# A change to a kernel

A Trainium2 kernel in raw Bass. Each change is traced through the code before it is run; then its result is given, and at the end why.

## The inputs

The reference program's inputs, by name, type and shape:

~~~text
x: float32 [12500, 64]
src: int32 [200000]
dst: int32 [200000]
edge_attr_32: float32 [200000, 32]
edge_weight: float32 [200000]
edge_weight_n2: float32 [200000]
L0_gnn_Wf1: float32 [160, 64]
L0_gnn_bf1: float32 [64]
L0_gnn_Ws1: float32 [160, 64]
L0_gnn_bs1: float32 [64]
L0_gnn_gw1: float32 [64]
L0_gnn_gb1: float32 [64]
L0_gnn_gm1: float32 [64]
L0_gnn_Wf2: float32 [160, 64]
L0_gnn_bf2: float32 [64]
L0_gnn_Ws2: float32 [160, 64]
L0_gnn_bs2: float32 [64]
L0_gnn_gw2: float32 [64]
L0_gnn_gb2: float32 [64]
L0_gnn_gm2: float32 [64]
L1_gnn_W: float32 [64, 64]
L1_gnn_b: float32 [64]
L1_gnn_deg_coeff: float32 [2]
L1_gnn_coeff_param: float32 [3]
L1_gnn_scale_param: float32 [1]
~~~

## The kernel

This version passes the check below. Parts that the changes do not touch are left out, as marked.

~~~python
from contextlib import ExitStack
import numpy as np
import concourse.bass as bass
from concourse import mybir
P = 128
N, E, D, DA = 12500, 200000, 64, 32
TILES = 4
COLS = TILES * P
NT = -(-N // P)
NP = NT * P
GROUPS = 2 * (-(-E // (4 * COLS)))
PAIRS = GROUPS // 2
NB = 4
TRIPS = GROUPS // NB
HALF = GROUPS * COLS
EP = 2 * HALF
SLOTS = 2 * TILES
CH = 7
CHUNKS = NT // CH
# ... lines 20 to 25 stand in the diff
CLASSES = 4
CB = CLASSES * NT
RW = D + 3
WEIGHT_AT, NORM_AT, ROW_AT = D, D + 1, D + 2
PARTS = 4
PART = 2 * P
UNIT = PARTS * PART
NU = 8
UNITS = -(-(EP // PART + NT) // (PARTS * NU)) * NU
# ... lines 35 to 43 left out
CLEARS = EP // P * D // ZI
# ... lines 45 to 48 left out
assert GROUPS % NB == 0 and NT % (2 * CH) == 0 and SEARCH * SEARCH == EP and N > (P - 1) * NT
# ... lines 50 to 55 left out
I32 = mybir.dt.int32
BF16 = mybir.dt.bfloat16
ds = bass.ds
class Steps:
    def __init__(self, engine, sem):
        self.engine, self.sem, self.total, self.k, self.at = engine, sem, 0, 0, 0
    def begin(self, trip=0, per=0):
        self.at, self.k = self.total + trip * per, 0
    def end(self, trips=1, per=None):
        assert per is None or per == self.k, (per, self.k)
        self.total += trips * self.k
        self.at, self.k = self.total, 0
    def then(self, instruction):
        self.need(self.put(instruction))
    def put(self, instruction):
        self.k += 1
        instruction.then_inc(self.sem, 1)
# ... lines 73 to 79 stand in the diff
            return ctx.enter_context(nc.sbuf_tensor(name, shape, dt))
        def psum(name, shape):
            return ctx.enter_context(nc.psum_tensor(name, shape, F32))
        def sem(name):
            return ctx.enter_context(nc.semaphore(name))
        def two(name):
            return [sem(f"{name}_{i}") for i in range(2)]
# ... lines 87 to 90 left out
        inj_d = dram("first_edge_rows", [EP + NP, D])
        sums_d = dram("running_sums", [EP + 1, D])
        ahead_d = dram("rows_gathered_ahead", [PAIRS * P, D])
        same_d = dram("same_dst", [EP], BF16)
# ... lines 95 to 97 left out
        inj_groups = inj_d[0:EP].rearrange("(g p r) f -> g p (r f)", p=P, r=SLOTS)
        sums_groups = sums_d[0:EP].rearrange("(g p r) f -> g p (r f)", p=P, r=SLOTS)
# ... lines 100 to 105 left out
        before = sb("before", [P, P])
        zeros = sb("zeros", [P, ZW])
        node_id_i = sb("node_id_i", [P, NT + 1], I32)
        node_id = sb("node_id", [P, NT + 1])
        drop_i = sb("drop_i", [P, NT], I32)
        drop = sb("drop", [P, NT])
        lane = sb("lane", [P, P])
        part_i = sb("part_i", [P, IDS], I32)
# ... lines 114 to 126 left out
        last_idx = sb("last_idx", [P, NT], I32)
        first_idx = sb("first_idx", [P, NT], I32)
        seam = sb("seam", [P, NT])
        seam_idx = sb("seam_idx", [P, 1], I32)
        weight = sb("weight", [P, GROUPS * SLOTS])
        src_idx = sb("src_idx", [P, GROUPS * SLOTS], I32)
        H = sb("H", [P, NT * D])
        X = sb("X", [P, NT * D])
        stage = sb("stage", [P, 2, CW])
        agg = sb("agg", [P, 2, CW])
        z = agg
        tmp = sb("tmp", [P, CW])
        total = sb("total", [P, CW])
        stat = sb("stat", [P, 8, D])
        small = sb("small", [P, 2, 5, CH])
        seam_get = sb("seam_get", [P, D])
        seam_row = sb("seam_row", [P, D])
        inj = sb("inj", [P, NB, SLOTS * D])
        same = sb("same", [P, NB, COLS], BF16)
        attr = sb("attr", [2 * DA + 1, NB, COLS])
        bucket_at = attr[0:1].rearrange("p b c -> p (b c)")[:, 0:2 * UNITS * PARTS].bitcast(I32).rearrange(
            "p (k n) -> p k n", k=2)
        G = sb("G", [P, NB, SLOTS * D])
        xd_t = sb("xd_t", [P, 2, COLS])
        arena = sb("arena", [P, 16800])
        def carve():
            at = [0]
            def tile(*shape, dt=F32):
                n = int(np.prod(shape))
                view = arena[:, at[0]:at[0] + n]
                at[0] += n
                if dt != F32:
                    view = view.bitcast(dt)
                names = "abc"[:len(shape)]
                sizes = dict(zip(names[1:], shape[1:]))
                return view.rearrange(f"p ({' '.join(names)}) -> p {' '.join(names)}", **sizes) if len(shape) > 1 else view
            return tile
# ... lines 164 to 176 stand in the diff
        gv = tile(2, 2, COLS)
        sum_t = tile(2, COLS)
        sums = tile(2, SLOTS * D)
        x2_t = tile(2, CH * P)[0:D + 1]
        hot = tile(NB, SLOTS * NT // 2).rearrange("p b c -> p (b c)").bitcast(BF16).rearrange("p (b c) -> p b c", b=NB)
        prefix = tile(5, NT)
        base = tile(CLASSES, NT)
# ... lines 184 to 194 left out
        rows = [t.rearrange("p (q c) -> p q c", q=PARTS) for t in (
            *(whole[:].rearrange("p b c -> p (b c)")[:, k * 2 * TILES * RW:(k + 1) * 2 * TILES * RW]
              for whole in (inj, G) for k in range(3)), tile(2 * TILES * RW), tile(2 * TILES * RW))]
        onehot_t = tile(2, SLOTS, P)
        w_msg = tile(2, SLOTS, D)
        prod = tile(SLOTS, D)
        dots = tile(8, SLOTS)
        put_idx = sb("put_idx", [P, NB, SLOTS], I32)
        ps_two = psum("ps_two", [P, 2, COLS])
        ps_inj, ps_g = ps_two[:, 0], ps_two[:, 1]
# ... lines 205 to 210 stand in the diff
        s_search = sem("search_inputs_loaded")
        s_edges = sem("edge_scalars_loaded")
        s_srcs = sem("src_loaded")
        s_weights = sem("weights_loaded")
        s_zeros = sem("zeros_set")
        s_tiles = sem("weight_tiles_zeroed")
        s_pool = sem("pool_constants")
        s_cleared = two("first_edge_rows_cleared")
        s_bclr = sem("bucket_rows_cleared")
        s_zero_row = sem("zero_row_cleared")
        s_same_set = sem("same_set")
        s_same = sem("same_stored")
        s_dve = sem("dve_steps")
        s_act = sem("act_steps")
# ... lines 225 to 234 stand in the diff
        s_stage = sem("stage_ready")
        s_scat = two("node_columns_scattered")
        s_table = two("chunk_stored")
        s_aggd = sem("agg_added")
        s_lasts = sem("last_edges_ready")
        s_agg = two("agg_gathered")
# ... lines 241 to 267 left out
        s_out_st = two("result_stored")
        s_ahead = two("gathered_ahead")
        s_ahead_st = two("ahead_stored")
        s_ahead_in = two("ahead_loaded")
# ... lines 272 to 315 left out
        def done(rnd, h, buf, back=0):
            return h * NB + (rnd * GROUPS + buf + 1 + NB - back)
        def cdone(rnd, h, buf, back=0):
            return h * 2 + (rnd * CHUNKS + buf + 1 + NB - back)
        def scattered(rnd, h):
            return h * (16 * CH) + 16 * CH * (rnd * CP + 1)
        def put_done(engine, rnd, h, buf):
            if rnd or not at_start(h):
                engine.wait_ge(s_scat[buf], scattered(rnd, h) - 16 * CH)
        def tabled(rnd, h, back=0):
            return h * 16 + 16 * (rnd * CP + 2 - back)
        def stored(rnd, h, buf, back=0):
# ... lines 328 to 335 left out
        def udone(h, buf, back=0):
# ... lines 337 to 346 left out
        def chunk(h, buf):
            return ds(h * (2 * CW) + buf * CW, CW)
        def ccols(h, buf):
            return ds(h * (2 * CH) + buf * CH, CH)
        halves = [slice(k * (NT // 2) * D, (k + 1) * (NT // 2) * D) for k in range(2)]
# ... lines 352 to 355 left out
        def across(ap, n):
            return ap.unsqueeze(1).to_broadcast([P, n, ap.shape[1]])
        def along(ap, n):
            return ap.unsqueeze(2).to_broadcast([P, ap.shape[1], n])
        def turned(ap, j):
            return ap.rearrange("p (q j) -> p q j", j=TILES)[:, :, j]
        def pipeline(engine, *stages, steps=None, per=0, n=NB, trips=TRIPS, peel=0):
            def step(i, buf):
                for stage_, lag in stages:
                    h = i + (buf - lag) // n
                    if not isinstance(h, int) or 0 <= h < trips:
                        stage_(h, (buf - lag) % n)
            lags = [lag for _, lag in stages]
            head, tail = max(1, -(-max(lags) // n)) + peel, trips + min(0, *lags) // n
            if steps:
                steps.begin()
            for k in range(n * head):
                step(k // n, k % n)
            if steps:
                steps.end()
            with engine.Fori(head, tail) as i:
                if steps:
                    steps.begin(i - head, per)
                for buf in range(n):
                    step(i, buf)
            if steps:
                steps.end(tail - head, per)
                steps.begin()
            for k in range(n * tail, n * trips + max(lags)):
                step(k // n, k % n)
            if steps:
                steps.end()
        block = ctx.enter_context(nc.Block())
        @block.sync
        def _(sp):
# ... lines 391 to 397 stand in the diff
            load(H[:], nodes(x), s_nodes)
            load(dst_i, dst_e, s_edges)
            load(weight[:], adj_e, s_edges)
            load(deg, deg_e, s_edges)
            load(seam_idx[:], seam_dst.to_broadcast([P, 1]), s_edges)
            load(coef_in[:, 0:2], deg_coeff.to_broadcast([P, 2]), s_edges)
            load(coef_in[:, 2:5], coeff_param.to_broadcast([P, 3]), s_edges)
            load(coef_in[:, 5:6], scale_param.to_broadcast([P, 1]), s_edges)
            with sp.Fori(0, CP) as i:
                for buf in range(2):
                    sp.wait_ge(s_ahead[buf], i * (16 * CH) + 16 * CH)
                    load(ahead_pairs[:, ccols(i, buf)], by_node(agg[:, buf]), s_ahead_st[buf])
            for buf in range(2):
                sp.wait_ge(s_ahead_st[buf], 16 * (CP + 1))
            sp.wait_ge(s_same_set, 1)
            load(same_d.rearrange("(p c) -> p c", p=P), same_all, s_same)
            sp.wait_ge(s_tiles, 1)
            for layer, (Wf, bf, Ws, bs, gw, gb, gm) in enumerate(conv):
                for k, (w, bias) in enumerate(((Wf, bf), (Ws, bs))):
                    for s in range(2):
                        o = slice(s * D, (s + 1) * D)
                        load(w_dst[o, layer, k, o], w[0:D, :], s_weights)
                        load(w_src[o, layer, k, o], w[D:2 * D, :], s_weights)
                        load(w_attr[s * DA:(s + 1) * DA, layer, k, o], w[2 * D:, :], s_weights)
                        load(w_attr[2 * DA:2 * DA + 1, layer, k, o], bias, s_weights)
                for k, v in enumerate((gw, gb, gm)):
                    load(norm_w[:, layer, k, :], v.to_broadcast([P, D]), s_weights)
            load(w_lin[0:D, :], W, s_weights)
            load(w_lin[D:D + 1, :], b, s_weights)
            sp.wait_ge(s_same, 16)
            for layer in range(3):
                for buf in range(2):
                    sp.wait_ge(s_scat[buf], scattered(layer, CP - 1))
                sp.wait_ge(s_sget, 16 * (layer + 1))
                load(inj_d[1:2, :], seam_get[0:1, :], s_sput)
                sp.wait_ge(s_sput, 16 * (layer + 1))
                def load_rows(h, buf):
                    sp.wait_ge(s_injt, done(layer, h, buf, NB))
                    load(inj[:, buf], inj_groups[ds(h * NB + buf, 1)].rearrange("a p c -> p (a c)"), s_load[buf])
                def load_flags(h, buf):
                    sp.wait_ge(s_scan if layer == 2 else s_sumt, done(layer, h, buf, NB))
                    for half in range(2):
                        load(same[half * D:(half + 1) * D, buf],
# ... lines 441 to 457 left out
                if layer == 2:
                    pipeline(sp, (load_rows, -2), (load_flags, -1))
# ... lines 460 to 462 left out
                pipeline(sp, (load_rows, -2), (load_ahead, -2), (load_attr, -1), (load_flags, -1), (store_sums, 4))
                for buf in range(2):
                    sp.wait_ge(s_stored[buf], stored(layer, TRIPS - 1, 2))
                load(seam_row[:], sums_d[EP - 2:EP - 1, :].to_broadcast([P, D]), s_seam)
                table_out = nodes((h_d, wh_d)[layer])
                with sp.Fori(0, CP) as i:
                    for buf in range(2):
                        sp.wait_ge(s_stage, cdone(layer + 1, i, buf))
                        load(table_out[:, chunk(i, buf)], stage[:, buf], s_table[buf])
                if layer == 0:
                    sp.wait_ge(s_hcopy, cdone(0, CP - 1, 1))
                    for at in (PADS_FROM, PADS_FROM + PAD_HALF):
                        load(H[P - 1:P, at:at + PAD_HALF], zeros[0:1, 0:PAD_HALF], s_pads)
            for buf in range(NB):
                sp.wait_ge(s_added[buf], 16 * SLOTS * TRIPS)
            def load_unit(h, buf):
                if not at_start(h):
                    sp.wait_ge(s_wm, udone(h, buf, NU))
                load(rows[buf], bucket_units[ds(h * NU + buf, 1)].rearrange("u p q c -> p (u q) c"), s_unit[buf])
            pipeline(sp, (load_unit, 0), n=NU, trips=UTRIPS)
            with sp.Fori(0, CP) as i:
                for buf in range(2):
                    sp.wait_ge(s_result, cdone(0, i, buf))
                    load(nodes(out)[:, chunk(i, buf)], H[:, chunk(i, buf)], s_out_st[buf])
            for buf in range(2):
                sp.wait_ge(s_out_st[buf], 16 * (CP + 1))
        @block.gpsimd
        def _(pool):
            pool.memset(ident[:], 0.0).then_inc(s_pool, 1)
            pool.memset(before[:], 1.0).then_inc(s_pool, 1)
            pool.wait_ge(s_pool, 2)
            pool.affine_select(out=ident[:], in_=ident[:], compare_op=ALU.not_equal, fill=1.0, base=0,
                               pattern=[[-1, P]], channel_multiplier=1).then_inc(s_pool, 1)
            pool.affine_select(out=before[:], in_=before[:], compare_op=ALU.is_gt, fill=0.0, base=0,
                               pattern=[[-1, P]], channel_multiplier=1).then_inc(s_pool, 1)
            pool.iota(node_id_i[:], pattern=[[1, NT + 1]], base=0, channel_multiplier=NT).then_inc(s_pool, 1)
# ... lines 499 to 504 stand in the diff
            def src_of(g, k):
                return src_idx[:, g * SLOTS + k:g * SLOTS + k + 1]
            def gather(out_, table_in, index, s):
                pool.indirect_dma_start(out_, None, table_in, bass.IndirectOffsetOnAxis(ap=index, axis=0)).then_inc(s, 16)
            def gather_ahead(begin, end):
                for i in range(begin, end):
                    for buf in range(2):
                        wait(s_ahead_st[buf], i * 16 + 16)
                        for c in range(CH):
# ... lines 514 to 547 stand in the diff
                        pool.wait_ge(s_table[buf], tabled(layer - 1, CP - 1))
                else:
                    pool.wait_ge(s_edges, 16 * 7)
                if layer:
                    pool.wait_ge(s_sput, 16 * layer)
                gather(seam_get[:], table_in, seam_idx[:], s_sget)
                def gather_group(g, first=0, to=SLOTS):
                    h, buf = g // NB, g % NB
                    if first == 0:
                        wait(s_gt, done(layer, h, buf, NB))
                    for k in range(first, to):
                        if layer < AHEAD and buf % 2 and k == SLOTS - 1:
                            continue
                        gather(G[:, buf, k * D:(k + 1) * D], table_in, src_of(g, k), s_gath[buf])
                def scatter_group(g):
                    h, buf = g // NB, g % NB
                    wait(s_pidx, done(0, h, buf))
                    wait(s_norm, done(0, h, buf))
                    wait(s_put, done(0, h, buf))
# ... lines 567 to 579 left out
                for buf in range(2):
                    pool.wait_ge(s_stored[buf], stored(layer, TRIPS - 1, 2))
                for k in range(CHUNKS):
                    wait(s_aggd, cdone(layer, k // 2, k % 2, 2))
                    for c in range(CH):
                        gather(agg[:, k % 2, c * D:(c + 1) * D], sums_d, last_idx[:, k * CH + c:k * CH + c + 1],
# ... lines 586 to 592 stand in the diff
                pe.wait_ge(s_scan, done(layer, h, buf, 1))
                for j in range(TILES):
                    mm = pe.transpose(turned(ps_inj, j), inj[:, buf, j * P:(j + 1) * P], ident[:])
                mm.then_inc(s_injt, 1)
            for layer in range(2):
                def turn_rows(h, buf):
# ... lines 599 to 603 left out
                    for j in range(TILES):
                        mm = pe.transpose(turned(ps_g, j), G[:, buf, j * P:(j + 1) * P], ident[:])
                    mm.then_inc(s_gt, 1)
                def products(h, buf):
                    pe.wait_ge(s_sumt, done(layer, h, buf, 2))
                    pe.wait_ge(s_attr[buf], loaded(16, layer, h))
                    for k in range(2):
                        pe.matmul(ps_gv[:, buf % 2, k], w_attr[:, layer, k], attr[:, buf], start=True, stop=False)
                    pe.wait_ge(s_xs, done(layer, h, buf))
                    for k in range(2):
                        pe.matmul(ps_gv[:, buf % 2, k], w_src[:, layer, k], xs_t[:, buf % 2], start=False, stop=False)
                    pe.wait_ge(s_scan, done(layer, h, buf))
                    for k in range(2):
                        mm = pe.matmul(ps_gv[:, buf % 2, k], w_dst[:, layer, k], xd_t[:, buf % 2], start=False, stop=True)
                    mm.then_inc(s_gates, 1)
                def turn_sums(h, buf):
                    pe.wait_ge(s_sumt, done(layer, h, buf))
                    pe.wait_ge(s_sums, done(layer, h, buf, 1))
                    for j in range(TILES):
                        mm = pe.transpose(ps_out[:, j * P:(j + 1) * P], turned(sum_t[:, buf % 2], j), ident[:])
                    mm.then_inc(s_turned, 1)
                def count(h, buf):
                    pe.wait_ge(s_hot, done(0, h, buf))
                    for k in range(2):
                        mm = pe.matmul(ps_pos[:, 0:CB], ones_b[:], hot[:, buf, k * CB:(k + 1) * CB],
                                       start=at_start(h) and buf + k == 0,
                                       stop=isinstance(h, int) and (h, buf, k) == (TRIPS - 1, NB - 1, 1))
                    mm.then_inc(s_counted, 1)
                pipeline(pe, (turn_rows, 0), (products, 1), (turn_sums, 3), *([(count, 2)] if layer == 0 else []))
                pe.wait_ge(s_part, 2 * layer + 1)
                pe.matmul(ps_out[:, 0:CW], ones[:], total[:], start=True, stop=True).then_inc(s_tot, 1)
                pe.wait_ge(s_part, 2 * layer + 2)
                pe.matmul(ps_out[:, 0:D], ones[:], stat[:, 2], start=True, stop=True).then_inc(s_tot, 1)
            with pe.Fori(0, CP) as i:
                for buf in range(2):
                    pe.wait_ge(s_z, cdone(0, i, buf))
                    pe.wait_ge(s_ztc, cdone(0, i, buf, 1))
                    pe.sem_inc(s_petick, 1)
                    for c in range(CH):
                        mm = pe.transpose(ps_gv[0:D, 0, c // TILES, c % TILES * P:(c % TILES + 1) * P],
                                          z[:, buf, c * D:(c + 1) * D], ident[:])
                    mm.then_inc(s_zt, 1)
                    pe.wait_ge(s_ztc, cdone(0, i, buf))
                    pe.wait_ge(s_whc, cdone(0, i, buf, 1))
                    for c in range(CH):
                        mm = pe.matmul(ps_out[:, c * D:(c + 1) * D], x2_t[:, buf, c * P:(c + 1) * P], w_lin[:],
                                       start=True, stop=True)
                    mm.then_inc(s_wh, 1)
            pe.wait_ge(s_prefix, 1)
            pe.wait_ge(s_stage, cdone(2, CP - 1, 1))
            pe.wait_ge(s_whc, cdone(0, CP - 1, 1))
            for c in range(IDS):
                to = (ps_out, ps_pos)[c // TILES]
                mm = pe.transpose(to[:, c % TILES * P:(c % TILES + 1) * P], part_bucket[:, c:c + 1].to_broadcast([P, P]),
                                  ident[:])
            mm.then_inc(s_bxs, 1)
            def turn_first(h, buf):
                turn_inj(2, h, buf)
            def count_group(h, buf):
                pe.wait_ge(s_hot, done(1, h, buf))
                pe.wait_ge(s_reached, done(0, h, buf, 1))
                for k in range(2):
                    mm = pe.matmul(ps_counts[buf % 2][:, 0:CB], ones_b[:], hot[:, buf, k * CB:(k + 1) * CB],
                                   start=k == 0, stop=k == 1)
                mm.then_inc(s_counted, 1)
            def turn_back(h, buf):
                pe.wait_ge(s_scan, done(2, h, buf))
                pe.wait_ge(s_sq, done(0, h, buf, 1))
                for j in range(TILES):
                    mm = pe.transpose(ps_g[:, j * P:(j + 1) * P], turned(xd_t[:, buf % 2], j), ident[:])
                mm.then_inc(s_wt, 1)
            def rank(h, buf):
# ... lines 676 to 678 left out
                for k in range(2):
                    pe.wait_ge(s_ranked[k], done(0, h, buf, 2))
                    to = ps_ranks[buf % 2][k][:, 0:CB]
# ... lines 682 to 689 left out
            def turn_marks(h, buf):
                pe.wait_ge(s_onehot, udone(h, buf))
                pe.wait_ge(s_atc, udone(h, buf, 2))
                for k in range(SLOTS):
                    mm = pe.transpose(turned_ps[:, buf % 2, k], onehot[:, buf % NB, k], ident[:])
                mm.then_inc(s_att, 1)
            buckets = []
            wh_flat = wh_rows.rearrange("p t f -> p (t f)")
            def pick(h, buf):
# ... lines 699 to 707 left out
                for k in range(SLOTS):
                    col = k % TILES * (D + 1)
                    mm = pe.matmul(ps_two[:, k // TILES, col:col + D + 1], onehot_t[:, buf % 2, k],
                                   wh_flat[:, ds(buckets[PARTS * (buf % 2) + k // 2], D + 1)], start=True, stop=True)
                mm.then_inc(s_wr, 1)
            def sum_unit(h, buf):
                pe.wait_ge(s_wm, udone(h, buf))
                pe.wait_ge(s_hadd, udone(h, buf, 2))
                for k in range(SLOTS):
                    mm = pe.matmul(summed[buf % 2][:, k // 2], onehot[:, buf % NB, k], w_msg[:, buf % 2, k],
                                   start=k % 2 == 0, stop=k % 2 == 1)
                mm.then_inc(s_outs, 1)
# ... lines 720 to 723 left out
        def _(act):
# ... lines 725 to 736 left out
            act.dma_start(sums_d[EP:EP + 1, :], zeros[0:1, 0:D]).then_inc(s_zero_row, 16)
            def wait(s, value):
                act.wait_ge(s, value)
                act.sem_inc(s_atick, 1)
# ... lines 741 to 748 left out
            for layer in range(2):
                def copy_rows(h, buf):
                    act.wait_ge(s_gt, done(layer, h, buf))
                    act.wait_ge(s_gates, done(layer, h, buf, 2))
                    nc.scalar.copy(xs_t[:, buf % 2], ps_g).then_inc(s_xs, 1)
# ... lines 754 to 762 left out
                def copy_sums(h, buf):
                    act.wait_ge(s_turned, done(layer, h, buf))
                    act.wait_ge(s_stored[buf % 2], stored(layer, h, buf, 1))
                    nc.scalar.copy(sums[:, buf % 2], ps_out[:]).then_inc(s_sums, 1)
                def clear_part(k):
                    act.dma_start(bucket_parts[:, ds(k * ZB, ZB)], zeros[:, 0:ZB]).then_inc(s_bclr, 16)
# ... lines 769 to 780 left out
                if layer == 0:
                    with act.Fori(0, CP) as i:
                        for buf in range(2):
                            wait(s_stage, cdone(1, i, buf))
                            nc.scalar.copy(H[:, chunk(i, buf)], stage[:, buf]).then_inc(s_hcopy, 1)
                    continue
                with act.Fori(0, CP) as i:
                    for buf in range(2):
                        act.wait_ge(s_lnv, cdone(0, i, buf))
                        nc.scalar.activation(small[:, buf, 2], small[:, buf, 2], ACT.Sqrt).then_inc(s_lnr, 1)
                        wait(s_z, cdone(0, i, buf))
                        nc.scalar.copy(H[:, chunk(i, buf)], z[:, buf]).then_inc(s_hcopy, 1)
                        act.wait_ge(s_zt, cdone(0, i, buf))
                        act.wait_ge(s_wh, cdone(0, i, buf, 2))
# ... lines 795 to 797 left out
                        act.wait_ge(s_wh, cdone(0, i, buf))
                        put_done(act, 2, i, buf)
                        act.wait_ge(s_table[buf], tabled(1, i, 1))
                        nc.scalar.copy(stage[:, buf], ps_out[:, 0:CW]).then_inc(s_stage, 1)
                        nc.scalar.copy(wh_rows[:, ccols(i, buf), 0:D], by_node(ps_out[:, 0:CW])).then_inc(s_whc, 1)
            def fill_put(h, buf):
# ... lines 804 to 808 left out
                nc.scalar.activation(sq[:, buf % 2], ps_g, ACT.Square).then_inc(s_sq, 1)
# ... lines 810 to 813 left out
            nc.scalar.activation(by_node(X[:]), wh_rows[:, :, 0:D], ACT.Square).then_inc(s_whsq, 1)
            def make_marks(h, buf):
                act.wait_ge(s_unit[buf], h * 16 + 16)
                act.wait_ge(s_outs, udone(h, buf, NB))
                row_now = rows[buf].rearrange("p q (j f) -> p (q j) f", f=RW)[:, :, ROW_AT]
# ... lines 819 to 823 left out
            def copy_marks(h, buf):
                act.wait_ge(s_att, udone(h, buf))
                act.wait_ge(s_wr, udone(h, buf, 2))
                nc.scalar.copy(onehot_t[:, buf % 2].rearrange("p k e -> p (k e)"),
                               ps_gv[:, buf % 2].rearrange("p k c -> p (k c)")).then_inc(s_atc, 1)
# ... lines 829 to 834 left out
            steps.end()
            copy_marks(0, 0)
            pipeline(act, (copy_marks, -1), (roots, 0), (make_marks, -3), steps=steps, per=NU, n=NU, trips=UTRIPS)
            def square_centred(h, buf):
                act.wait_ge(s_mid, cdone(0, h, buf))
                act.wait_ge(s_lnv, cdone(1, h, buf, 2))
                nc.scalar.activation(agg[:, buf], H[:, chunk(h, buf)], ACT.Square).then_inc(s_midsq, 1)
            def final_roots(h, buf):
                act.wait_ge(s_lnv, cdone(1, h, buf))
                nc.scalar.activation(small[:, buf, 2], small[:, buf, 2], ACT.Sqrt).then_inc(s_lnr, 1)
            pipeline(act, (square_centred, 0), (final_roots, 1), n=2, trips=CP)
        @block.vector
        def _(dve):
# ... lines 848 to 851 left out
            for s in by_two:
                dve.sem_inc(s, NB)
            for pair in by_sp:
                for s in pair:
                    dve.sem_inc(s, 16)
            for t in (w_dst, w_src):
                v.memset(t[:], 0.0)
            v.memset(w_attr[:], 0.0).then_inc(s_tiles, 1)
# ... lines 860 to 895 stand in the diff
                    (first, now), (first, ds(h * (2 * CH) + buf * CH + 1, CH)), (valid, now), (row, now),
                    (first_idx, now)))
                then(v.tensor_tensor(ok, e, f, ALU.is_gt))
                then(v.scalar_tensor_tensor(ok, node_id[:, now], float(N), ok, ALU.is_lt, ALU.mult))
                then(v.tensor_scalar(r, f, float(HALF), float(EP - 1), ALU.is_ge, ALU.mult))
                then(v.scalar_tensor_tensor(r, f, 2.0, r, ALU.mult, ALU.subtract))
# ... lines 902 to 920 stand in the diff
            then(v.scalar_tensor_tensor(row, row, float(EP + 2), valid, ALU.subtract, ALU.mult))
            then(v.tensor_scalar(last_idx[:], row, float(EP), None, ALU.add))
            dve.sem_inc(s_lasts, 1)
            then(v.tensor_scalar(seam[:], f, float(HALF), None, ALU.is_lt))
            then(v.scalar_tensor_tensor(seam[:], e, float(HALF), seam[:], ALU.is_gt, ALU.mult))
            dve.wait_ge(s_edges, 16 * 7)
# ... lines 927 to 929 left out
            then(v.tensor_reduce(coef[:, 4:5], coef_in[:, 2:5], AX.X, ALU.max))
            then(v.tensor_scalar(coef[:, 0:3], coef_in[:, 2:5], coef[:, 4:5], None, ALU.subtract))
            v.scalar_tensor_tensor(coef[:, 3:4], coef_in[:, 5:6], -1.0, coef_in[:, 5:6], ALU.mult,
                                   ALU.min).then_inc(s_deg, 1)
            steps.end()
# ... lines 935 to 941 left out
            then(v.tensor_reduce(coef[:, 6:7], coef[:, 0:3], AX.X, ALU.add))
# ... lines 943 to 945 left out
            then(v.tensor_tensor(coef[:, 11:12], coef[:, 8:9], coef[:, 9:10], ALU.subtract))
# ... lines 947 to 950 left out
            then(v.tensor_scalar(deg_tmp, deg_tmp, MAGIC, None, ALU.subtract))
            then(v.scalar_tensor_tensor(bucket[:], deg_tmp, -float(NT), deg, ALU.mult, ALU.add))
            then(v.tensor_scalar(row_of[:], deg_tmp, -1.0, None, ALU.mult))
            dve.sem_inc(s_setup, 1)
            steps.end()
# ... lines 956 to 965 left out
            def layer_norm(t, rnd, h, buf):
# ... lines 967 to 973 left out
                dve.wait_ge(s_lnr, cdone(rnd, h, buf))
                then(v.reciprocal(m[:, 4], m[:, 2]))
                return v.tensor_tensor(t, by_node(t), along(m[:, 4], D), ALU.mult)
            def mark_buckets(rnd, h, buf):
# ... lines 978 to 981 left out
                at = ds(h * (NB * SLOTS) + buf * SLOTS, SLOTS)
                ids = bucket[:, at]
# ... lines 984 to 987 left out
            def start_buckets():
# ... lines 989 to 1000 left out
                for c in range(IDS):
                    then(v.tensor_scalar(junk_, ends, part_id[:, c:c + 1], 0.0, ALU.is_le, ALU.add,
                                         accum_out=part_bucket[:, c:c + 1]))
# ... lines 1004 to 1007 left out
                dve.sem_inc(s_prefix, 1)
            for layer in range(2):
# ... lines 1010 to 1015 left out
                def fold(h, buf):
                    dve.wait_ge(s_gates, done(layer, h, buf))
                    v.tensor_scalar(gv[:, buf % 2, 0], ps_gv[:, buf % 2, 0], GATE_MIN, None, ALU.max).then_inc(s_fold, 1)
# ... lines 1019 to 1032 left out
                def add_sums(h, buf):
# ... lines 1034 to 1036 left out
                    dve.wait_ge(s_agg[buf], h * (16 * CH) + 16 * CH * (layer * CP + 1))
                    v.tensor_tensor(hc, hc, agg[:, buf], ALU.add).then_inc(s_aggd, 1)
                    dve.wait_ge(s_aggd, cdone(layer, h, buf))
# ... lines 1040 to 1053 left out
                dve.sem_inc(s_part, 1)
# ... lines 1055 to 1074 left out
                with dve.Fori(0, CP) as i:
                    steps.begin(i, 4 if layer == 0 else 20)
                    for buf in range(2):
# ... lines 1078 to 1080 left out
                        if layer == 0:
                            dve.wait_ge(s_table[buf], tabled(0, i, 1))
                            dve.wait_ge(s_hcopy, cdone(0, i, buf, 2))
                            put_done(dve, 1, i, buf)
                            v.scalar_tensor_tensor(stage[:, buf], tmp[:], SLOPE, tmp[:], ALU.mult,
                                                   ALU.max).then_inc(s_stage, 1)
                            dve.wait_ge(s_stage, cdone(1, i, buf))
                            continue
                        dve.wait_ge(s_zt, cdone(0, i, buf, 2))
                        dve.wait_ge(s_hcopy, cdone(1, i, buf, 2))
# ... lines 1091 to 1101 left out
            v.tensor_copy(reached[:, 0], base.rearrange("p c t -> p (c t)")).then_inc(s_reached, 1)
# ... lines 1103 to 1112 left out
            def place_group(h, buf):
# ... lines 1114 to 1123 left out
                v.tensor_reduce(put[:, buf, :, NORM_AT], by_node(sq[:, buf % 2]), AX.X, ALU.add).then_inc(s_norm, 1)
            pipeline(dve, (mark_group, 0), (carry_group, 1), (add_counts, 1), (place_group, 2), steps=steps, per=2 * NB)
            dve.wait_ge(s_whc, cdone(0, CP - 1, 1))
# ... lines 1127 to 1130 left out
            v.tensor_reduce(wh_rows[:, :, D], by_node(X[:]), AX.X, ALU.add).then_inc(s_whn, 1)
# ... lines 1132 to 1196 left out
            steps.end()
            def centre(h, buf):
                t, m = H[:, chunk(h, buf)], small[:, buf]
                then(v.tensor_reduce(m[:, 0], by_node(t), AX.X, ALU.add))
                then(v.tensor_scalar(m[:, 1], m[:, 0], -1.0 / D, None, ALU.mult))
                v.tensor_tensor(t, by_node(t), along(m[:, 1], D), ALU.add).then_inc(s_mid, 1)
            def spread(h, buf):
                m = small[:, buf]
                dve.wait_ge(s_midsq, cdone(0, h, buf))
                dve.wait_ge(s_result, cdone(0, h, buf, 2))
                then(v.tensor_reduce(m[:, 3], by_node(agg[:, buf]), AX.X, ALU.add))
                v.tensor_scalar(m[:, 2], m[:, 3], 1.0 / D, EPS, ALU.mult, ALU.add).then_inc(s_lnv, 1)
            def divide(h, buf):
                t, m = H[:, chunk(h, buf)], small[:, buf]
                dve.wait_ge(s_lnr, cdone(1, h, buf))
                dve.wait_ge(s_mid, cdone(0, h, buf))
                then(v.reciprocal(m[:, 4], m[:, 2]))
                v.tensor_tensor(t, by_node(t), along(m[:, 4], D), ALU.mult).then_inc(s_result, 1)
            pipeline(dve, (centre, 0), (divide, 2), (spread, 1), steps=steps, per=8, n=2, trips=CP)
_OUT = (N, D)
def kernel(**inputs):
# ... lines 1218 to 1220 left out
    def edges(w, fill):
        padded = np.full((EP,) + w.shape[1:], fill, w.dtype)
        padded[:E] = w
        return padded
    def by_slot(w):
        return np.ascontiguousarray(w.reshape(2, GROUPS, P, TILES).transpose(2, 1, 3, 0).reshape(P, -1))
    x = np.zeros((NP, D), a["x"].dtype)
    x[:N] = a["x"]
    src, dst = edges(a["src"], 0), edges(a["dst"], N)
    dst_prev = np.concatenate([np.full(1, -1, dst.dtype), dst[:-1]])
    dst_prev[HALF] = -1
# ... lines 1232 to 1239 stand in the diff
    }
    for layer in (1, 2):
        for name in ("Wf", "bf", "Ws", "bs", "gw", "gb", "gm"):
            w = a[f"L0_gnn_{name}{layer}"]
            arrays[f"{name}{layer}"] = w if w.ndim == 2 else w.reshape(1, -1)
    arrays["W"] = a["L1_gnn_W"]
    for name in ("b", "deg_coeff", "coeff_param", "scale_param"):
        arrays[name] = a[f"L1_gnn_{name}"].reshape(1, -1)
    arrays = {k: np.ascontiguousarray(w) for k, w in arrays.items()}
    nc = bacc.Bacc("TRN2", target_bir_lowering=False, num_devices=1)
    ap = {k: nc.dram_tensor(f"in_{k}", w.shape, mybir.dt.from_np(w.dtype), kind="ExternalInput").ap()
# ... lines 1251 to 1257 stand in the diff
    return result.results[0]["out"][:N]
~~~

## The check

Each version is built for the chip and then run in the instruction-level simulator with its race detector on. The run must end, and the outputs must be finite and agree with the reference within bounds. A version can fail by a data race, a semaphore race, a deadlock, NaN or inf, wrong values, a read of memory that it has not written, or a refusal by the build. The simulator fills memory that was never written with NaN and refuses most reads of bytes that still belong to an earlier tile. The race detector takes semaphore waits and drains, with what follows from them, as order. Queue order serves between TensorE's matmuls and transposes, except in the row-tile case below; on another engine it does not order a compute instruction's write after an earlier compute instruction's read, whatever the distance. It also counts as data races, when nothing orders them, two engines on one PSUM bank and 32-partition quadrant, reads included; two matmuls from different row tiles of one tiling mode into one bank and quadrant; and two Pool instructions in which different Q7 cores both read or both write the same 16 partitions, the cores being counted from each operand's start partition. A wait on an engine's compute instruction covers its earlier compute instructions. Most reads of SBUF or PSUM bytes last written under another tensor's name are refused, padding included.

## Change 1, to the kernel above

~~~diff
--- before.py
+++ after.py
@@ -20,6 +20,8 @@
 CP = CHUNKS // 2
 CW = CH * D
 SEARCH = 448
+SEARCH_TILES = 4
+SP = SEARCH // SEARCH_TILES
 AHEAD = 1
 PADS_FROM = (N - (P - 1) * NT) * D
 PAD_HALF = (NT * D - PADS_FROM) // 2
@@ -73,7 +75,7 @@
         return self.k
     def need(self, k):
         self.engine.wait_ge(self.sem, self.at + k)
-def gnn(nc, x, dst_rows, dst_blocks, dst_prev, block_last, seam_dst, src_g, dst_e, adj_e, deg_e,
+def gnn(nc, x, dst_rows, dst_blocks, dst_prev, seam_dst, src_g, dst_e, adj_e, deg_e,
         attr_t, conv, W, b, deg_coeff, coeff_param, scale_param, out):
     with ExitStack() as ctx:
         def sb(name, shape, dt=F32):
@@ -164,13 +166,21 @@
         tile = carve()
         dst_now, dst_was, dst_i = (tile(GROUPS * SLOTS, dt=I32) for _ in range(3))
         deg, deg_tmp = tile(GROUPS * SLOTS), tile(GROUPS * SLOTS)
-        last_i, last_f, junk = tile(SEARCH, dt=I32), tile(SEARCH), tile(SEARCH)
-        block_rows = tile(2, CH, SEARCH, dt=I32)
+        junk = tile(SEARCH)
+        below = tile(2, SEARCH_TILES, CH * P)
+        blocks = below[:, 1].rearrange("p k n -> p (k n)").bitcast(I32).rearrange("p (a k c) -> p a k c", a=2, c=SEARCH)
+        below_end = stage[:].rearrange("p b c -> p (b c)")[:, 0:SEARCH_TILES * P].rearrange("p (k n) -> p k n", n=P)
+        rises = G[:].rearrange("p b c -> p (b c)")[:, 0:SEARCH_TILES * (SEARCH + 1)].rearrange(
+            "p (k c) -> p k c", c=SEARCH + 1)
+        ids_i, ids = (inj[:].rearrange("p b c -> p (b c)")[:, k * CH * P:(k + 1) * CH * P] for k in range(2))
+        ids_i = ids_i.bitcast(I32)
+        bounds = tmp[:, 0:SEARCH_TILES * (CHUNKS + 1)]
+        bound_0 = total[:, 0:SEARCH_TILES]
+        bound = total[:, SEARCH_TILES:3 * SEARCH_TILES].rearrange("p (b k) -> p b k", b=2)
         search = tile(2, 3, CH)
         first, valid, row = tile(NT + 1), tile(NT), tile(NT)
         same_all = tile(EP // P // 2, dt=BF16)
         lane_i = tile(P, dt=I32)
-        block_idx = sb("block_idx", [P, 2, CH], I32)
         tile = carve()
         squares = tile(NT * D)
         xs_t = tile(2, COLS)
@@ -205,6 +215,7 @@
         ps_pos = psum("ps_pos", [P, COLS])
         ps_gv = psum("ps_gv", [P, 2, 2, COLS])
         ps_out = psum("ps_out", [P, COLS])
+        found = (*(ps_gv[:, a, k] for a in range(2) for k in range(2)), ps_inj, ps_g, ps_pos)
         ps_ranks = ((ps_pos, ps_out), (ps_gv[:, 1, 0], ps_gv[:, 1, 1]))
         ps_counts = (ps_gv[:, 0, 0], ps_gv[:, 0, 1])
         s_nodes = sem("x_loaded")
@@ -225,10 +236,12 @@
         s_ptick = sem("pool_waited")
         s_atick = sem("act_waited")
         s_petick = sem("pe_waited")
-        s_bidx = sem("block_idx_ready")
-        s_rows = two("block_rows_gathered")
-        s_end_idx = sem("end_block_idx_ready")
-        s_end_rows = sem("end_block_gathered")
+        s_bidx = sem("block_steps_ready")
+        s_blocks = sem("dst_blocks_loaded")
+        s_found = sem("block_rows_found")
+        s_read = sem("block_rows_read")
+        s_end_idx = sem("end_steps_ready")
+        s_end_rows = sem("end_block_found")
         s_deg = sem("deg_ready")
         s_dega = sem("deg_activated")
         s_setup = sem("setup_done")
@@ -391,7 +404,10 @@
             def load(out_, in_, s):
                 sp.dma_start(out_, in_).then_inc(s, 16)
             load(src_idx[:], src_g, s_srcs)
-            load(last_i, block_last.to_broadcast([P, SEARCH]), s_search)
+            by_tile = "(k p) c -> p k c"
+            load(blocks[0:SP, 0], dst_blocks.rearrange(by_tile, p=SP), s_blocks)
+            load(blocks[1:SP, 1, 0], dst_blocks[0:SP - 1], s_blocks)
+            load(blocks[0:SP, 1, 1:SEARCH_TILES], dst_blocks[SP - 1:SEARCH - 1].rearrange(by_tile, p=SP), s_blocks)
             load(dst_now, dst_rows, s_search)
             load(dst_was, dst_prev, s_search)
             load(X[:], nodes(x), s_nodes)
@@ -499,6 +515,7 @@
             pool.iota(drop_i[:], pattern=[[P, NT]], base=EP, channel_multiplier=1).then_inc(s_pool, 1)
             pool.iota(lane_i, pattern=[[1, P]], base=0, channel_multiplier=0).then_inc(s_pool, 1)
             pool.iota(part_i[:], pattern=[[P, IDS]], base=0, channel_multiplier=1).then_inc(s_pool, 1)
+            pool.iota(ids_i, pattern=[[1, CH], [NT, P]], base=0, channel_multiplier=0).then_inc(s_pool, 1)
             def wait(s, value):
                 pool.wait_ge(s, value)
                 pool.sem_inc(s_ptick, 1)
@@ -514,34 +531,22 @@
                             pair = (i * 2 + buf) * CH + c
                             gather(agg[:, buf, c * D:(c + 1) * D], x, src_of(2 * pair + 1, SLOTS - 1), s_ahead[buf])
             pool.wait_ge(s_srcs, 16)
-            pool.wait_ge(s_end_idx, 1)
-            gather(block_rows[:, 1, 0], dst_blocks, block_idx[:, 1, 0:1], s_end_rows)
-            gather_ahead(0, CP // 2)
-            def find_column(h, buf, c):
-                if c == 0:
-                    wait(s_bidx, cdone(0, h, buf))
-                gather(block_rows[:, buf, c], dst_blocks, block_idx[:, buf, c:c + 1], s_rows[buf])
+            gather_ahead(0, CP)
             def put_column(layer, h, buf, c):
                 if c == 0:
                     wait(s_stage, cdone(layer, h, buf))
                 if layer == 0 and buf == 0 and c == 0 and at_start(h):
-                    gather_ahead(CP // 2, CP)
                     for half in range(2):
                         pool.wait_ge(s_cleared[half], 8 * CLEARS)
                 col = (2 * h + buf) * CH + c
+                rows_now = stage[:, buf, c * D:(c + 1) * D] if layer else X[:, col * D:(col + 1) * D]
                 pool.indirect_dma_start(
                     inj_d, bass.IndirectOffsetOnAxis(ap=first_idx[:, col:col + 1], axis=0),
-                    stage[:, buf, c * D:(c + 1) * D], None).then_inc(s_scat[buf], 16)
+                    rows_now, None).then_inc(s_scat[buf], 16)
             for layer in range(3):
-                stages = []
-                for c in range(CH):
-                    if layer == 0:
-                        stages.append((lambda h, buf, c=c: find_column(h, buf, c), 0))
-                    stages.append((lambda h, buf, c=c: put_column(layer, h, buf, c), 0 if layer else 3))
-                for k in range(CHUNKS + stages[-1][1]):
-                    for stage_, lag in stages:
-                        if 0 <= k - lag < CHUNKS:
-                            stage_((k - lag) // 2, (k - lag) % 2)
+                for k in range(CHUNKS):
+                    for c in range(CH):
+                        put_column(layer, k // 2, k % 2, c)
                 table_in = (x, h_d, wh_d)[layer]
                 if layer:
                     for buf in range(2):
@@ -586,7 +591,21 @@
                                s_agg[k % 2])
         @block.tensor
         def _(pe):
-            pe.wait_ge(s_pool, 8)
+            pe.wait_ge(s_end_idx, 1)
+            for k in range(SEARCH_TILES):
+                mm = pe.matmul(ps_out[:, 0:SEARCH + 1], below_end[0:SP, k], rises[0:SP, k], start=k == 0,
+                               stop=k == SEARCH_TILES - 1)
+            mm.then_inc(s_end_rows, 1)
+            def find_rows(h, buf):
+                pe.wait_ge(s_bidx, cdone(0, h, buf))
+                for c in range(CH):
+                    pe.wait_ge(s_read, h * (2 * CH) + (buf * CH + c + 1))
+                    for k in range(SEARCH_TILES):
+                        mm = pe.matmul(found[c][:, 0:SEARCH + 1], below[0:SP, buf, k, c * P:(c + 1) * P], rises[0:SP, k],
+                                       start=k == 0, stop=k == SEARCH_TILES - 1)
+                    mm.then_inc(s_found, 1)
+            pipeline(pe, (find_rows, 0), n=2, trips=CP)
+            pe.wait_ge(s_pool, 9)
             pe.wait_ge(s_weights, 16 * (2 * 19 + 2))
             def turn_inj(layer, h, buf):
                 pe.wait_ge(s_load[buf], loaded(16, layer, h))
@@ -860,36 +879,53 @@
             v.memset(ones[:], 1.0)
             v.memset(attr[2 * DA:2 * DA + 1], 1.0)
             v.memset(ones_b[:], 1.0)
+            v.memset(blocks[0:1, 1, 0].bitcast(F32), 0.0)
+            dve.sem_inc(s_read, CH)
+            def find_end_steps():
+                for k in range(SEARCH_TILES):
+                    at = CHUNKS * SEARCH_TILES + k
+                    step = v.tensor_scalar(below_end[0:SP, k], ids[0:SP, 0:P], bounds[0:SP, at:at + 1], None, ALU.is_gt)
+                step.then_inc(s_end_idx, 1)
             steps.begin()
             then(v.memset(xd_t[:, 1, COLS - 1:COLS], 0.0))
-            dve.wait_ge(s_search, 48)
+            then(v.memset(rises[:, :, SEARCH], 1.0))
+            then(v.memset(rises[0:1, 0, SEARCH:SEARCH + 1], 0.0))
+            dve.wait_ge(s_blocks, 48)
+            v.tensor_tensor(rises[0:SP, :, 0:SEARCH], blocks[0:SP, 0], blocks[0:SP, 1], ALU.subtract)
+            then(v.tensor_copy(bound_0[0:SP], blocks[0:SP, 1, :, SEARCH - 1]))
+            then(v.memset(bound_0[0:1, 0:1], -1.0))
+            for i in range(CHUNKS + 1):
+                shifted = v.tensor_scalar(bounds[0:SP, i * SEARCH_TILES:(i + 1) * SEARCH_TILES], bound_0[0:SP],
+                                          -float(CH * i), None, ALU.add)
+            then(shifted)
+            dve.wait_ge(s_pool, 9)
+            then(v.tensor_copy(ids, ids_i))
+            find_end_steps()
+            dve.wait_ge(s_search, 32)
             v.tensor_tensor(same_all, dst_now, dst_was, ALU.is_equal).then_inc(s_same_set, 1)
-            then(v.tensor_copy(last_f, last_i))
-            dve.wait_ge(s_pool, 8)
             then(v.tensor_copy(node_id[:], node_id_i[:]))
             then(v.tensor_copy(drop[:], drop_i[:]))
             then(v.tensor_copy(lane[:], lane_i))
             then(v.tensor_copy(part_id[:], part_i[:]))
             then(v.tensor_tensor(upto[:], ones[:], before[:], ALU.subtract))
             steps.end()
-            def find_blocks(at, buf, n):
-                then(v.tensor_scalar(search[:, buf, 0, 0:n], node_id[:, at], 0.0, None, ALU.add))
-                for c in range(n):
-                    then(v.tensor_scalar(junk, last_f, search[:, buf, 0, c:c + 1], 0.0, ALU.is_lt, ALU.add,
-                                         accum_out=search[:, buf, 1, c:c + 1]))
-                then(v.tensor_scalar(search[:, buf, 2, 0:n], search[:, buf, 1, 0:n], float(SEARCH - 1), None, ALU.min))
-                return v.tensor_scalar(block_idx[:, buf, 0:n], search[:, buf, 2, 0:n], 0.0, None, ALU.add)
-            def find_edges(at, buf, n):
-                for c in range(n):
-                    then(v.tensor_scalar(junk, block_rows[:, buf, c], search[:, buf, 0, c:c + 1], 0.0, ALU.is_lt,
-                                         ALU.add, accum_out=search[:, buf, 1, c:c + 1]))
-                then(v.scalar_tensor_tensor(first[:, at], search[:, buf, 2, 0:n], float(SEARCH),
-                                            search[:, buf, 1, 0:n], ALU.mult, ALU.add))
             def find_block(h, buf):
-                find_blocks(ccols(h, buf), buf, CH).then_inc(s_bidx, 1)
+                then(v.tensor_scalar(search[:, buf, 0], node_id[:, ccols(h, buf)], 0.0, None, ALU.add))
+                at = ds(h * (2 * SEARCH_TILES) + buf * SEARCH_TILES, SEARCH_TILES)
+                then(v.tensor_scalar(bound[0:SP, buf], bounds[0:SP, at], 0.0, None, ALU.add))
+                for k in range(SEARCH_TILES):
+                    step = v.tensor_scalar(below[0:SP, buf, k], ids[0:SP], bound[0:SP, buf, k:k + 1], None, ALU.is_gt)
+                step.then_inc(s_bidx, 1)
+            def find_edge_in(rows, to, buf, c):
+                then(v.tensor_scalar(junk, rows[:, 0:SEARCH], search[:, buf, 0, c:c + 1], 0.0, ALU.is_lt, ALU.add,
+                                     accum_out=search[:, buf, 1, c:c + 1]))
+                then(v.scalar_tensor_tensor(to, rows[:, SEARCH:SEARCH + 1], float(SEARCH), search[:, buf, 1, c:c + 1],
+                                            ALU.mult, ALU.add))
             def find_edge(h, buf):
-                dve.wait_ge(s_rows[buf], h * (16 * CH) + 16 * CH)
-                find_edges(ccols(h, buf), buf, CH)
+                for c in range(CH):
+                    dve.wait_ge(s_found, h * (2 * CH) + (buf * CH + c + 1))
+                    find_edge_in(found[c], first[:, ds(h * (2 * CH) + (buf * CH + c), 1)], buf, c)
+                    dve.sem_inc(s_read, 1)
             def stage_x(h, buf):
                 now = ccols(h, buf)
                 f, e, ok, r, idx_now = (w[:, at] for w, at in (
@@ -902,19 +938,16 @@
                 then(v.tensor_tensor(r, r, drop[:, now], ALU.subtract))
                 then(v.tensor_tensor(r, r, ok, ALU.mult))
                 then(v.tensor_tensor(r, r, drop[:, now], ALU.add))
-                then(v.tensor_scalar(idx_now, r, 0.0, None, ALU.add))
-                put_done(dve, 0, h, buf)
-                v.tensor_scalar(stage[:, buf], X[:, chunk(h, buf)], 1.0, None, ALU.mult).then_inc(s_stage, 1)
+                v.tensor_scalar(idx_now, r, 0.0, None, ALU.add).then_inc(s_stage, 1)
             steps.begin()
-            end = slice(NT, NT + 1)
-            find_blocks(end, 1, 1).then_inc(s_end_idx, 1)
-            dve.wait_ge(s_end_rows, 16)
-            find_edges(end, 1, 1)
+            then(v.tensor_copy(search[:, 1, 0, 0:1], node_id[:, NT:NT + 1]))
+            dve.wait_ge(s_end_rows, 1)
+            find_edge_in(ps_out, first[:, NT:NT + 1], 1, 0)
             steps.end()
-            dve.wait_ge(s_nodes, 32)
-            pipeline(dve, (find_block, 0), (find_edge, 1), (stage_x, 2), steps=steps, per=2 * (CH + 2 + CH + 1 + 8),
+            pipeline(dve, (find_block, 0), (find_edge, 1), (stage_x, 2), steps=steps, per=2 * (2 + 2 * CH + 7),
                      n=2, trips=CP, peel=1)
             steps.begin()
+            dve.wait_ge(s_stage, cdone(0, CP - 1, 1))
             f, e = first[:, 0:NT], first[:, 1:NT + 1]
             then(v.tensor_scalar(row, e, float(HALF), float(EP - 1), ALU.is_gt, ALU.mult))
             then(v.scalar_tensor_tensor(row, e, 2.0, row, ALU.mult, ALU.subtract))
@@ -1232,8 +1265,7 @@
     attr = edges(a["edge_attr_32"], 0).reshape(2, GROUPS, COLS, DA).transpose(1, 0, 3, 2)
     arrays = {
         "x": x, "dst_rows": dst.reshape(P, EP // P), "dst_blocks": dst.reshape(SEARCH, SEARCH),
-        "dst_prev": dst_prev.reshape(P, EP // P), "block_last": dst.reshape(SEARCH, SEARCH)[:, -1].reshape(1, SEARCH),
-        "seam_dst": dst[HALF:HALF + 1].reshape(1, 1), "src_g": by_slot(src),
+        "dst_prev": dst_prev.reshape(P, EP // P), "seam_dst": dst[HALF:HALF + 1].reshape(1, 1), "src_g": by_slot(src),
         "dst_e": by_slot(dst),
         "adj_e": by_slot(edges(a["edge_weight"], 0)), "deg_e": by_slot(edges(a["edge_weight_n2"], 0)),
         "attr_t": attr.reshape(GROUPS, 2 * DA, COLS),
@@ -1251,7 +1283,7 @@
           for k, w in arrays.items()}
     out = nc.dram_tensor("out", [NP, D], F32, kind="ExternalOutput").ap()
     conv = [[ap[f"{name}{layer}"] for name in ("Wf", "bf", "Ws", "bs", "gw", "gb", "gm")] for layer in (1, 2)]
-    gnn(nc, ap["x"], ap["dst_rows"], ap["dst_blocks"], ap["dst_prev"], ap["block_last"], ap["seam_dst"],
+    gnn(nc, ap["x"], ap["dst_rows"], ap["dst_blocks"], ap["dst_prev"], ap["seam_dst"],
         ap["src_g"], ap["dst_e"], ap["adj_e"], ap["deg_e"], ap["attr_t"], conv, ap["W"], ap["b"],
         ap["deg_coeff"], ap["coeff_param"], ap["scale_param"], out)
     result = run_bass_kernel_spmd(nc, [{f"in_{k}": w for k, w in arrays.items()}], core_ids=[0])
~~~

### Trace

1. Hunks in order.
 - Constants: `SEARCH_TILES = 4`, `SP = 112`.
 - Signature: `block_last` leaves.
 - Arena: `below`, `blocks` replace `last_i`, `last_f`, `block_rows`. Views are placed in `stage`, `G`, `inj`, `tmp`, `total`.
 - PSUM: `found` names seven banks.
 - Semaphores: `s_blocks`, `s_found`, `s_read` arrive, `s_rows` goes.
 - sync: three block loads.
 - gpsimd: one iota, no block gathers, `gather_ahead(0, CP)`, and layer 0 scatters straight from `X`.
 - tensor: search matmuls, `s_pool` 9.
 - vector: setup, search and `stage_x` rewritten; `put_done`, the copy into `stage` and `dve.wait_ge(s_nodes, 32)` removed.
 - Host: arrays adjusted.

2. Sizes: NT=98, NP=12544, GROUPS=196, EP=200704=448*448, CH=7, CHUNKS=14, CP=7, CW=448. The first carve holds 5*1568=7840 words, `junk` 448, `below` 2*4*896=7168, `search` 42, then 99+98+98, `same_all` 784, `lane_i` 128: total 16705 of 16800. The old middle part was 1344+6272=7616 words, equal to 448+7168, so later views keep their offsets. `rises` takes 1796 of 2048 words, the ids views 1792 of 2048, `below_end` 512 of 896, `bounds` 60 of 448. All fit.

3. Does the algebra return the right block? Block b sits at partition b%112, tile b//112. The shifted load gives k=0, p=1..111 rows 0..110, and k=1..3 rows 111..446. Block 0's predecessor is set by `v.memset(blocks[0:1, 1, 0].bitcast(F32), 0.0)`, disjoint from the loads. `rises` is row minus previous row. `bound_0` is the previous block's last element, -1 for block 0. Summing the rises with id > bound telescopes to block B, where B is the number of blocks whose last element is below the id. With an id above 12500 all 448 terms count and the row is block 447, as the old `min` gave. Column 448 holds ones except zero for block 0, and sums to B. The values are correct.

4. Are the ids right? The iota gives c + 98*p at c*128+p. Chunk i compares with `bound_0` minus 7*i, equivalent to node p*98+7*i+c. The end uses i=14, hence shift 98 and c=0, equal to `node_id[:, NT]`. The middle chunk h=3, buf=1 is i=7, bounds columns 28:32, matching h*8+buf*4. The step closes on `at = ds(h * (2 * SEARCH_TILES) + buf * SEARCH_TILES, SEARCH_TILES)`.

5. Matmuls: stationary [112,128], moving [112,449], fp32 output of 1796 bytes, within a 2 KiB bank. The first has start=True. `found` names four `ps_gv` banks, two `ps_two` banks and `ps_pos`; the end result is in `ps_out`. VectorE reads found[c] while TensorE writes found[c+1], in another bank. Each `scalar_tensor_tensor` has one PSUM tensor input, the other being `search`, as the Trainium skill's PSUM page requires of VectorE.

6. Handshakes. `dve.sem_inc(s_read, CH)` gives 7. Chunk 0 needs 1..7 and passes. Chunk 1, c=0 needs 8, met after the first read of chunk 0. Chunk 13, c=6 needs 6*14+7+7=98, while 7 plus 91 reads of chunks 0..12 gives 98. `s_found` runs 1..98. The increment follows a `then`, so both PSUM reads have completed. No cycle appears.

7. Reuse of `below`: VectorE runs find_block(k), find_edge(k-1), stage_x(k-2). find_block(k) comes after find_edge(k-2), which waited for all seven `s_found` values of the same buffer. `blocks` lies in `below[:, 1]`; its reads finish before the `then` on `bound_0`. Closed.

8. Step counts: find_block 2, find_edge 14, stage_x 7 (three for r and ok after the two ok and two r lines). The new `per` is 2*(2+14+7)=46 and agrees. The last index write signals `s_stage`, and the next VectorE phase waits for cdone(0, 6, 1)=18=4+14.

9. Borrowed buffers. `G` is refilled only after Pool has waited for the last `s_stage`, which follows the last `s_found`; `inj` is loaded after `s_scat`, later still. `stage` is next written in the layer-0 norm, after `s_end_rows`. The iota raises `s_pool` to 9, and both consumers wait for 9. Later users of `tmp` and `total` start in omitted lines; the printed uses come after the search.

10. Pool order: `gather_ahead(0, CP)` exchanges only with sync through `s_ahead` and `s_ahead_st`, and sync reaches those loads without needing Pool's scatters. The search on TensorE needs only VectorE. No deadlock follows.

11. Who orders the new `X` read? The write is `load(X[:], nodes(x), s_nodes)`. Previously VectorE passed `dve.wait_ge(s_nodes, 32)`, copied X into `stage`, and `s_stage` carried that order to Pool. Now Pool reads `X[:, col * D:(col + 1) * D]` after `wait(s_stage, ...)` and `s_cleared`. The new VectorE chain waits `s_blocks` 48, `s_pool` 9 and `s_search` 32, whose loads were issued before X and say nothing of its completion. The printed Pool code waits `s_srcs` and `s_ahead_st`, never `s_nodes`.

12. Can later SP loads stand in? `s_ahead_st` comes from loads issued on the same engine after X. The Trainium skill's DMA page says completion is not FIFO per issuing engine, so a later load's semaphore does not cover X on SDMA engines that the later load does not use. `s_cleared` is raised by clears whose issuing lines are omitted; a hidden ScalarE wait on `s_nodes` before them would carry the order. No printed wait on `s_nodes` supplies it.

13. `H` loses its order too. `load(H[:], nodes(x), s_nodes)` is later modified by `v.tensor_tensor(hc, hc, agg[:, buf], ALU.add)` (the `hc` definition is omitted, and appears to be the H chunk). The removed wait was VectorE's printed one; `s_edges` 112 belongs to other loads. This is a second instance, met later.

14. Weighing: values, space, banks and search semaphores close. The first fault is the layer-0 indirect DMA reading `X` against the SP load of `X`, with no wait on `s_nodes` between them in the printed lines. In time the load probably lands first, so the numbers would look right and the detector would report the pair. The forecast is a data race, with the omitted ScalarE lines as the main doubt.

Verdict before the run: it fails with a data race (chance of passing: 24 in 100).

### Result

The version passed the check. It also gave the right result on a Trainium2 chip.

## Why change 1 passed

A near version read memory that it had not written, or went out of bounds:

~~~text
RuntimeError: Attempt to read data for sbuf tensor tmp (id: 39) accessed memory that's partially uninitialized
~~~

From that version to this one:

~~~diff
--- before.py
+++ after.py
@@ -881,6 +881,4 @@
             v.memset(ones_b[:], 1.0)
             v.memset(blocks[0:1, 1, 0].bitcast(F32), 0.0)
-            v.memset(rises[:, :, SEARCH], 1.0)
-            v.memset(rises[0:1, 0, SEARCH:SEARCH + 1], 0.0)
             dve.sem_inc(s_read, CH)
             def find_end_steps():
@@ -891,4 +889,6 @@
             steps.begin()
             then(v.memset(xd_t[:, 1, COLS - 1:COLS], 0.0))
+            then(v.memset(rises[:, :, SEARCH], 1.0))
+            then(v.memset(rises[0:1, 0, SEARCH:SEARCH + 1], 0.0))
             dve.wait_ge(s_blocks, 48)
             v.tensor_tensor(rises[0:SP, :, 0:SEARCH], blocks[0:SP, 0], blocks[0:SP, 1], ALU.subtract)
@@ -912,6 +912,6 @@
             def find_block(h, buf):
                 then(v.tensor_scalar(search[:, buf, 0], node_id[:, ccols(h, buf)], 0.0, None, ALU.add))
-                then(v.tensor_scalar(bound[:, buf], bounds[:, ds(h * (2 * SEARCH_TILES) + buf * SEARCH_TILES,
-                                                                SEARCH_TILES)], 0.0, None, ALU.add))
+                at = ds(h * (2 * SEARCH_TILES) + buf * SEARCH_TILES, SEARCH_TILES)
+                then(v.tensor_scalar(bound[0:SP, buf], bounds[0:SP, at], 0.0, None, ALU.add))
                 for k in range(SEARCH_TILES):
                     step = v.tensor_scalar(below[0:SP, buf, k], ids[0:SP], bound[0:SP, buf, k:k + 1], None, ALU.is_gt)
@@ -948,4 +948,5 @@
                      n=2, trips=CP, peel=1)
             steps.begin()
+            dve.wait_ge(s_stage, cdone(0, CP - 1, 1))
             f, e = first[:, 0:NT], first[:, 1:NT + 1]
             then(v.tensor_scalar(row, e, float(HALF), float(EP - 1), ALU.is_gt, ALU.mult))
~~~

The easiest place to break was the partition range. `SP = SEARCH // SEARCH_TILES` is 112, and `shifted = v.tensor_scalar(bounds[0:SP, ...], bound_0[0:SP], ...)` writes only those partitions. `bounds` is a view of `tmp`, which has 128 partitions, and no printed line writes rows 112 to 127 of it before the search.

The near version copied `bound[:, buf]` from `bounds[:, ds(...)]`, all 128 rows. The message names `tmp` as partially uninitialized, which fits this read. The passing line is `then(v.tensor_scalar(bound[0:SP, buf], bounds[0:SP, at], 0.0, None, ALU.add))`. The next reads stay inside it: `ids[0:SP]`, `bound[0:SP, buf, k:k + 1]`, and matmul operands `below[0:SP, ...]` and `rises[0:SP, k]`.

The deciding rule is the check's: most reads of memory never written are refused, and the read in this `tensor_scalar` is one of them. The code supplies the 112 rows and the message names the tensor. The surplus rows of `bound` fed nothing printed, so harm on a chip from that read is unlikely (not run).

The values hold because the rises telescope to the wanted block, and `s_read` starts at 7 and reaches 98, the last value TensorE needs. No race on `X` was reported, and no printed line waits on `s_nodes`.

The trace in hindsight. Steps 13 and 14 went wrong. Steps 11 and 12 truly noted that `dve.wait_ge(s_nodes, 32)` was removed and that no printed line waits on `s_nodes`. Step 13 then stated as fact that `H` loses its order, and step 14 turned a missing printed wait into a forecast, although step 12 had named the order through `s_cleared` that could still exist. The run reported no race on `X` or on `H`, the second fault of step 13. That a later load's semaphore does not cover an earlier load on SDMA engines that the later one does not use remains right by the Trainium skill's DMA page.

No step compared the 112 written rows with the rows read. Step 4 checked only the columns of `bounds`, and step 5 only the matmul shapes. The slices `0:SP` on both sides of the copy would have closed it.

Step 3 took the ones and the zero of `rises` column 448 without checking that the two overlapping memsets are ordered; `then(...)` around each does that. Recounted, 16705 words, 46 steps, 18 and 98 stand.

To carry over. When a search is repacked onto fewer than 128 partitions inside a borrowed full-height tensor, compare the partition slice of every read, small copies included, with that of the write that fills it.
